# A change to a kernel

A Trainium2 kernel in raw Bass. Each change is traced through the code before it is run; then its result is given, and at the end why.

## The inputs

From the reference program:

~~~python
kernel_name = 'mk_xattn_ffn_d1_seqx_r8_14cac1'
~~~

The reference program's inputs, by name, type and shape:

~~~text
x: float32 [2, 256, 256]
ctx_512: float32 [2, 512, 64]
L0_xattn_Wq: float32 [2048, 256]
L0_xattn_w_kc_q: float32 [16, 128, 192]
L0_xattn_w_kc_kv: float32 [16, 128, 64]
L0_xattn_W_qr: float32 [16, 192, 64]
L0_xattn_W_kr: float32 [16, 64, 64]
L0_xattn_Wo: float32 [256, 2048]
L0_ffn_pweight: float32 [256, 256, 4]
L0_ffn_nweight: float32 [256, 256, 4]
L0_ffn_exps: float32 [4]
L0_ffn_bexps: float32 [4]
L0_ffn_mask_weight: float32 [4]
L0_ffn_scale: float32 [1]
L0_ffn_pbias: float32 [256, 4]
L0_ffn_nbias: float32 [256, 4]
L0_ffn_biasscale: float32 [1]
~~~

## The kernel

This version passes the check below. Lines that stand in the diff are not repeated here, as marked.

~~~python
from contextlib import ExitStack
import concourse.bass as bass
from concourse import mybir
from concourse.alu_op_type import AluOpType as ALU
import numpy as np
B, S, D = 2, 256, 256
L, DC = 512, 64
H, K, CQ, R = 16, 128, 192, 64
NB = 4
P = 128
TT = S // P
T = B * TT
LT = L // P
# ... lines 14 to 26 stand in the diff
    return STEPS * p + STEPS - 1 + b
def xattn_ffn_kernel(nc, x, ctx_512, Wq, w_kc_q, w_kc_kv, W_qr, W_kr, Wo, pweight, nweight, exps, bexps,
                     mask_weight, scale, pbias, nbias, biasscale, rope_cos, rope_sin, out):
    f32 = mybir.dt.float32
    f32r = mybir.dt.float32r
    ACT = mybir.ActivationFunctionType
    AX = mybir.AxisListType.X
    x_dram = x.rearrange("b (t p) d -> p (b t) d", p=P)
    out_dram = out.rearrange("b (t p) d -> p (b t) d", p=P)
    ctx_dram = ctx_512.rearrange("b (t p) d -> p (b t) d", p=P)
# ... lines 37 to 46 stand in the diff
    nb_dram = nbias.rearrange("(t o) n -> o t n", o=P)
    with ExitStack() as stack:
        def sb(name, shape, dt=f32):
            return stack.enter_context(nc.sbuf_tensor(name, shape, dt))
        def bank(name):
            return stack.enter_context(nc.psum_tensor(name, [P, 512], f32))
        def sem(name):
            return stack.enter_context(nc.semaphore(name))
        x_rows = sb("x_rows", [P, T, D])
        ctx_rows = sb("ctx_rows", [P, B * LT, DC])
# ... lines 57 to 67 stand in the diff
        nb = sb("nb", [P, DT, NB])
        bits = sb("bits", [P, 4, NB])
        mask_t = sb("mask_t", [P, NB])
        scales = sb("scales", [P, 2])
        ident = sb("ident", [P, P])
        neg_half = sb("neg_half", [P, T])
        stats = sb("stats", [P, T, 6])
        moments = sb("moments", [P, T, 2])
# ... lines 76 to 87 stand in the diff
        v = sb("v", [P, D])
        m_t = sb("m_t", [P, D])
        m = sb("m", [P, DT, 2 * DC])
        q_hl = sb("q_hl", [P, 2 * B, S], f32r)
        n_all = sb("n_all", [P, NP, D])
        neg_max = sb("neg_max", [P, TILES])
        row_sum = sb("row_sum", [P, TILES])
        row_inv = sb("row_inv", [P, TILES])
        probs = sb("probs", [P, TILES, L])
        probs_t = sb("probs_t", [P, B, LT, 2, S])
        ctx_t = sb("ctx_t", [P, NP, T * P])
        w_ffn = sb("w_ffn", [P, DT, D])
        w_ffn_t = sb("w_ffn_t", [P, DT, D])
        b_raw = sb("b_raw", [P, DT])
        b_col = sb("b_col", [P, DT])
        b_rows = sb("b_rows", [P, D])
        x2 = sb("x2", [P, T, D])
        x2b = sb("x2b", [P, T, D])
        h_t = sb("h_t", [P, 2, D])
        y = sb("y", [P, T, D])
        score_bank = [bank("score0"), bank("score1")]
# ... lines 109 to 115 stand in the diff
        zeros_made = sem("zeros_made")
        rstd_made = sem("rstd_made")
        dve_chain = sem("dve_chain")
        pool_chain = sem("pool_chain")
        act_chain = sem("act_chain")
# ... lines 121 to 129 stand in the diff
        work_made = sem("work_made")
        work_taken = sem("work_taken")
        q_hi_made = sem("q_hi_made")
        scored = sem("scored")
        max_made = sem("max_made")
        exp_made = sem("exp_made")
        inv_made = sem("inv_made")
        inv_seen = sem("inv_seen")
        norm_made = sem("norm_made")
        transposed = sem("transposed")
        probs_taken = sem("probs_taken")
        ctx_made = sem("ctx_made")
        ctx_taken = sem("ctx_taken")
        tanh_made = sem("tanh_made")
        ffn_w_made = sem("ffn_w_made")
        bias_made = sem("bias_made")
        ffn_w_transposed = sem("ffn_w_transposed")
        ffn_w_taken = sem("ffn_w_taken")
        bias_spread = sem("bias_spread")
        bias_taken = sem("bias_taken")
        attn_out = sem("attn_out")
        x2_made = sem("x2_made")
        h_transposed = sem("h_transposed")
        h_taken = sem("h_taken")
        ffn_out = sem("ffn_out")
        x2b_made = sem("x2b_made")
        y_made = sem("y_made")
        stored = sem("stored")
        block = stack.enter_context(nc.Block())
        @block.sync
# ... lines 160 to 195 stand in the diff
            def link(instruction):
                chain[0] += 1
                instruction.then_inc(pool_chain, 1)
                pool.wait_ge(pool_chain, chain[0])
            pool.memset(wkr[:], 0.0).then_inc(zeros_made, 1)
            link(pool.memset(neg_half[:], -0.5))
# ... lines 202 to 209 stand in the diff
                e = probs[:, j, :]
                pool.tensor_scalar(e, e, row_inv[:, j:j + 1], 1.0, ALU.mult, ALU.mult).then_inc(norm_made, 1)
# ... lines 212 to 230 stand in the diff
                act.dma_start(scales[:, n:n + 1], vec.rearrange("(a n) -> a n", a=1).broadcast_to([P, 1]))\
# ... lines 232 to 243 stand in the diff
                act.wait_ge(work_made, count)
                for h in range(2):
                    last = act.activation(q_hl[0:64, 2 * b + h, :], g[64 * h:64 * h + 64, 0:S], ACT.Copy)
                last.then_inc(q_hi_made, 1)
            def exponentials(t, j):
                act.wait_ge(max_made, t + 1)
                act.activation(probs[:, j, :], score_bank[j % 2][:], ACT.Exp, bias=neg_max[:, j:j + 1],
                               accum_out=row_sum[:, j:j + 1]).then_inc(exp_made, 1)
            def take_transposed(t, j):
                act.wait_ge(transposed, t + 1)
                b, h, tt = j // (2 * TT), j // TT % 2, j % TT
                act.activation(probs_t[:, b, :, h, tt * P:tt * P + P],
                               trans_bank[j % 2][:].rearrange("p (l t) -> p l t", l=LT),
                               ACT.Copy).then_inc(probs_taken, 1)
            def one_pair(i, first=False, last=False):
                for j in range(TILES):
# ... lines 260 to 283 stand in the diff
        @block.vector
        def _(dve):
            chain = [0]
            def link(instruction):
                chain[0] += 1
                instruction.then_inc(dve_chain, 1)
                dve.wait_ge(dve_chain, chain[0])
            def norm_stats(rows, t):
                link(dve.bn_stats(stats[:, t, :], rows[:, t, :]))
                link(dve.bn_aggr(moments[:, t, :], stats[:, t, :]))
            def norm_apply(rows, t, count):
# ... lines 295 to 336 stand in the diff
                for h in range(2):
                    last = dve.tensor_tensor(q_hl[64:128, 2 * b + h, :], g[64 * h:64 * h + 64, 0:S],
                                             q_hl[0:64, 2 * b + h, :].bitcast(f32), ALU.subtract)
                last.then_inc(work_taken, 1)
            def maxima(t, j):
                dve.wait_ge(scored, t + 1)
                dve.tensor_reduce(neg_max[:, j:j + 1], score_bank[j % 2][:], axis=AX, op=ALU.max,
                                  negate=True).then_inc(max_made, 1)
            def inverses(t, j):
                dve.wait_ge(exp_made, t + 1)
                dve.reciprocal(row_inv[:, j:j + 1], row_sum[:, j:j + 1]).then_inc(inv_made, 1)
            def take_ctx(i, b):
                dve.wait_ge(ctx_made, B * i + b + 1)
                dve.tensor_copy(ctx_t[:, bass.ds(i, 1), b * S:b * S + S].rearrange("q a s -> q (a s)"),
                                ctx_bank[:, 0:S]).then_inc(ctx_taken, 1)
            def ffn_weights(j):
                if j == 0:
                    dve.wait_ge(mask_made, 1)
                    link(dve.tensor_scalar(bits[:, 3, :], mask_t[:], 0.5, 0.5, ALU.mult, ALU.add))
                    link(dve.tensor_tensor(bits[:, 3, :], bits[:, 3, :], bits[:, 0, :], ALU.mult))
                    link(dve.tensor_scalar(bits[:, 3, :], bits[:, 3, :], scales[:, 0:1], 0.5, ALU.mult, ALU.mult))
                if j == 1:
                    link(dve.tensor_tensor(pb[:], pb[:], nb[:], ALU.subtract))
                    for t in range(DT):
                        last = dve.tensor_tensor(pb[:, t, :], pb[:, t, :], bits[:, 1, :], ALU.mult)
                    link(last)
                    link(dve.tensor_reduce(b_raw[:], pb[:], axis=AX, op=ALU.add))
                    link(dve.tensor_scalar(b_raw[:], b_raw[:], -1.0, 1.0, ALU.max, ALU.min))
                    link(dve.tensor_scalar(b_raw[:], b_raw[:], LEVELS, ROUND, ALU.mult, ALU.add))
                    link(dve.tensor_scalar(b_raw[:], b_raw[:], -ROUND, 1.0 / LEVELS, ALU.add, ALU.mult))
                    dve.tensor_scalar(b_col[:], b_raw[:], scales[:, 1:2], None, ALU.mult).then_inc(bias_made, 1)
                if j in (3, 5):
                    ot = (j - 3) // 2
                    dve.wait_ge(tanh_made, 2 * ot + 2)
                    link(dve.tensor_tensor(pw[:, ot, :], pw[:, ot, :], nw[:, ot, :], ALU.subtract))
                if j in (4, 6):
                    ot = (j - 4) // 2
                    w_bits = pw[:, ot, :].rearrange("o (i n) -> o i n", n=NB)
                    link(dve.tensor_scalar(w_ffn[:, ot, :], w_bits[:, :, 0], bits[:, 3, 0:1], None, ALU.mult))
                    for n in range(1, NB):
                        last = dve.scalar_tensor_tensor(w_ffn[:, ot, :], w_bits[:, :, n], bits[:, 3, n:n + 1],
                                                        w_ffn[:, ot, :], ALU.mult, ALU.add)
                        if n < NB - 1:
                            link(last)
                    last.then_inc(ffn_w_made, 1)
# ... lines 382 to 473 stand in the diff
                elif n == C_:
                    last = pe.transpose(g[:, 0:P], wkr_c[:, P:2 * P], ident[:])
                elif n == V_:
                    pe.wait_ge(ld_wq, 16 * (p + 1))
                    for h in range(2):
                        last = pe.matmul(g[64 * h:64 * h + 64, 0:D], c[:, h * R:h * R + R], wq[:, h, :],
                                         start=True, stop=True)
                elif n == MT_:
                    last = pe.matmul(g[:, 0:D], wkr_c[:, 0:P], v[:], start=True, stop=True)
                elif n == M_:
                    for t in range(DT):
                        last = pe.transpose(g[:, t * P:t * P + P], m_t[:, t * P:t * P + P], ident[:])
                last.then_inc(work_made, 1)
# ... lines 487 to 493 stand in the diff
                b, h, tt = j // (2 * TT), j // TT % 2, j % TT
                if j % (2 * TT) == 0:
                    pe.wait_ge(work_taken, q_count(i, b))
                pe.wait_ge(exp_made, t - 1)
                q = q_hl[:, 2 * b + h, tt * P:tt * P + P]
                pe.matmul(score_bank[j % 2][:], q, k_hi[:, b, :], start=True, stop=False)
                pe.matmul(score_bank[j % 2][:], q, k_lo[:, b, :], start=False, stop=True).then_inc(scored, 1)
            def transpose_probs(t, j, fresh=False):
                pe.wait_ge(norm_made, t + 1)
                if not fresh:
                    pe.wait_ge(probs_taken, t - 1)
                for lt in range(LT):
                    last = pe.transpose(trans_bank[j % 2][:, lt * P:lt * P + P],
                                        probs[:, j, lt * P:lt * P + P], ident[:])
                last.then_inc(transposed, 1)
            def contexts(i, b, fresh=False):
                pe.wait_ge(probs_taken, TILES * i + 2 * TT * (b + 1))
                if not fresh:
                    pe.wait_ge(ctx_taken, B * i + b)
                for lt in range(LT):
                    for h in range(2):
                        last = pe.matmul(ctx_bank[64 * h:64 * h + 64, 0:S],
                                         kv[:, b * LT + lt, h * DC:h * DC + DC], probs_t[:, b, lt, h, :],
                                         start=(lt == 0), stop=(lt == LT - 1))
                last.then_inc(ctx_made, 1)
# ... lines 519 to 541 stand in the diff
                        contexts(i, 0, fresh=first)
            def scores_first(j):
                if j == 0:
                    pe.wait_ge(work_taken, q_count(0, 0))
# ... lines 546 to 610 stand in the diff
def rope_tables():
    f = np.float32
    inv_freq = f(1.0) / np.power(10000.0, np.arange(0, DC, 2) / DC).astype(f)
    angle = np.arange(L, dtype=f)[:, None] * inv_freq[None, :]
    sin = np.repeat(np.sin(angle), 2, axis=-1)
    cos = np.repeat(np.cos(angle), 2, axis=-1)
    sin[:, :DC // 2] = -sin[:, :DC // 2]
    return cos.astype(f), sin.astype(f)
def kernel(**inputs):
    import concourse.bacc as _bacc
    from concourse.bass_utils import run_bass_kernel_spmd as _run
    nc = _bacc.Bacc("TRN2", target_bir_lowering=False, num_devices=1)
    cos, sin = rope_tables()
    given = [(name, np.ascontiguousarray(inputs[name])) for name in _INS] + [("rope_cos", cos), ("rope_sin", sin)]
    arrays, args = {}, []
    for name, a in given:
        arrays[f"in_{name}_dram"] = a
        args.append(nc.dram_tensor(f"in_{name}_dram", a.shape, mybir.dt.from_np(a.dtype), kind="ExternalInput").ap())
    args.append(nc.dram_tensor("out_0_dram", (B, S, D), mybir.dt.float32, kind="ExternalOutput").ap())
    xattn_ffn_kernel(nc, *args)
    r = _run(nc, [arrays], core_ids=[0])
    return r.results[0]["out_0_dram"]
~~~

## The check

Each version is built for the chip and then run in the instruction-level simulator with its race detector on. The run must end, and the outputs must be finite and agree with the reference within bounds. A version can fail by a data race, a semaphore race, a deadlock, NaN or inf, wrong values, a read of memory that it has not written, or a refusal by the build. The simulator fills memory that was never written with NaN and refuses most reads of bytes that still belong to an earlier tile.

## Change 1, to the kernel above

~~~diff
--- before.py
+++ after.py
@@ -14,13 +14,15 @@
 DT = D // P
 NP = H // 2
 QH = CQ // 2
+BK = 32
 TILES = B * 2 * TT
 LAG = 3
 EPS = 1e-5
 LEVELS = float(2 ** NB - 1)
 ROUND = 1.5 * 2.0 ** 23
-Q1, WKT_, WOT_, CT_, N_, C_, V_, MT_, M_, Q0 = range(10)
-STEPS = 10
+Q1, CT_, C_, V_, MT_, M_, N_, Q0 = range(8)
+STEPS = 8
+SLOT_OF = {CT_: 1, C_: 2, V_: 3, MT_: 4, M_: 5, N_: 5, Q0: 6}
 def step_count(p, n):
     return STEPS * p + n
 def q_count(p, b):
@@ -37,10 +39,10 @@
     cos_dram = rope_cos.rearrange("(t p) d -> p t d", p=P)
     sin_dram = rope_sin.rearrange("(t p) d -> p t d", p=P)
     wq_dram = Wq.rearrange("(h k) d -> k h d", k=K)
-    wk_dram = w_kc_q.rearrange("h k q -> k h q")
+    wk_dram = w_kc_q.rearrange("h (i r) (s j c) -> j r s (h i) c", r=BK, s=2, c=BK)
     wkv_dram = w_kc_kv.rearrange("h k d -> k h d")
-    wqr_dram = W_qr.rearrange("h (q s) r -> q h (s r)", s=2)
-    wo_dram = Wo.rearrange("(t o) k -> o t k", o=P)
+    wqr_dram = W_qr.rearrange("h (s q) r -> q (h s) r", s=2)
+    wo_dram = Wo.rearrange("(i r) (h j c) -> j r h i c", r=BK, j=K // BK, c=BK)
     pw_dram = pweight.rearrange("(t o) i n -> o t (i n)", o=P)
     nw_dram = nweight.rearrange("(t o) i n -> o t (i n)", o=P)
     pb_dram = pbias.rearrange("(t o) n -> o t n", o=P)
@@ -57,11 +59,11 @@
         cos = sb("cos", [P, LT, DC])
         sin = sb("sin", [P, LT, DC])
         wq = sb("wq", [P, 2, D])
-        wk = sb("wk", [P, 2, CQ])
+        wk = sb("wk", [QH, 2, 2 * K])
         wkv = sb("wkv", [P, 2, DC])
-        wqr = sb("wqr", [QH, 2, 2 * R])
+        wqr = sb("wqr", [QH, 4, R])
         wkr = sb("wkr", [P, P])
-        wo = sb("wo", [P, DT, 2 * K])
+        wo = sb("wo", [P, 2, D])
         pw = sb("pw", [P, DT, D * NB])
         nw = sb("nw", [P, DT, D * NB])
         pb = sb("pb", [P, DT, NB])
@@ -76,12 +78,12 @@
         var_eps = sb("var_eps", [P, T])
         rstd = sb("rstd", [P, T])
         xn = sb("xn", [P, T, D])
-        hq_t = sb("hq_t", [P, DT, T * P])
+        hq_t = sb("hq_t", [P, B, DT, S])
         rot = sb("rot", [P, B * LT, DC])
         kv = sb("kv", [P, B * LT, 2 * DC])
         k_hi = sb("k_hi", [P, B, L], f32r)
         k_lo = sb("k_lo", [P, B, L], f32r)
-        wk_t = sb("wk_t", [QH, 4, K])
+        wk_t = sb("wk_t", [QH, 2, 2 * K])
         wo_t = sb("wo_t", [P, 2, D])
         wkr_c = sb("wkr_c", [P, 2 * P])
         c = sb("c", [P, 2 * R])
@@ -109,7 +111,8 @@
         trans_bank = [bank("trans0"), bank("trans1")]
         ctx_bank = bank("ctxb")
         work = [bank("work0"), bank("work1")]
-        ld_x, ld_ctx, ld_rope, ld_small, ld_ffn = (sem("ld_" + s) for s in ("x", "ctx", "rope", "small", "ffn"))
+        ld_rope, ld_small, ld_ffn = (sem("ld_" + s) for s in ("rope", "small", "ffn"))
+        ld_x, ld_ctx = ([sem(f"ld_{s}{b}") for b in range(B)] for s in ("x", "ctx"))
         ld_wq, ld_wk, ld_wkv, ld_wqr, ld_wkr, ld_wo = (
             sem("ld_" + s) for s in ("wq", "wk", "wkv", "wqr", "wkr", "wo"))
         ident_made = sem("ident_made")
@@ -121,9 +124,11 @@
         mask_made = sem("mask_made")
         var_made = sem("var_made")
         xn_made = sem("xn_made")
+        wk_turned = sem("wk_turned")
+        wo_turned = sem("wo_turned")
         hq_transposed = sem("hq_transposed")
         hq_taken = sem("hq_taken")
-        kv_made = sem("kv_made")
+        kv_made = [sem(f"kv_made{b}") for b in range(B)]
         k_transposed = sem("k_transposed")
         k_hi_made = sem("k_hi_made")
         k_taken = sem("k_taken")
@@ -160,36 +165,76 @@
         def _(sp):
             def pair_of(dram, p):
                 return dram[:, bass.ds(2 * p, 2), :]
-            def load_pair(p, first=False):
-                def free(n):
-                    if not first:
-                        sp.wait_ge(work_made, step_count(p - 1, n))
-                free(WKT_)
-                sp.dma_start(wk[:], pair_of(wk_dram, p)).then_inc(ld_wk, 16)
-                free(WOT_)
-                sp.dma_start(wo[:], wo_dram[:, :, bass.ds(2 * K * p, 2 * K)]).then_inc(ld_wo, 16)
-                free(CT_)
-                sp.dma_start(wqr[:], pair_of(wqr_dram, p)).then_inc(ld_wqr, 16)
+            def load_keys_side(p, first=False):
+                if not first:
+                    sp.wait_ge(wk_turned, p)
+                for j in range(QH // BK):
+                    sp.dma_start(wk[j * BK:j * BK + BK, :, :].rearrange("r s (i c) -> r s i c", c=BK),
+                                 wk_dram[j, :, :, bass.ds(8 * p, 8), :]).then_inc(ld_wk, 16)
+                if not first:
+                    sp.wait_ge(work_made, step_count(p - 1, CT_))
+                sp.dma_start(wqr[:], wqr_dram[:, bass.ds(4 * p, 4), :]).then_inc(ld_wqr, 16)
                 if first:
                     sp.wait_ge(zeros_made, 1)
                 for h in range(2):
                     sp.dma_start(wkr[64 * h:64 * h + 64, 64 * h:64 * h + 64],
                                  W_kr[bass.ds(2 * p + h, 1), :, :].rearrange("h d r -> (h d) r"))\
                       .then_inc(ld_wkr, 16)
-                free(N_)
+            def load_rest(p, first=False):
+                if not first:
+                    sp.wait_ge(wo_turned, p)
+                for j in range(K // BK):
+                    for h in range(2):
+                        sp.dma_start(wo[j * BK:j * BK + BK, h, :].rearrange("r (i c) -> r i c", c=BK),
+                                     wo_dram[j, :, bass.ds(2 * p + h, 1), :, :].rearrange("r h i c -> r (h i) c"))\
+                          .then_inc(ld_wo, 16)
+                if not first:
+                    sp.wait_ge(work_made, step_count(p - 1, V_))
+                sp.dma_start(wq[:], pair_of(wq_dram, p)).then_inc(ld_wq, 16)
+                if not first:
+                    sp.wait_ge(work_made, step_count(p - 1, N_))
                 sp.dma_start(wkv[:], pair_of(wkv_dram, p)).then_inc(ld_wkv, 16)
-                free(V_)
-                sp.dma_start(wq[:], pair_of(wq_dram, p)).then_inc(ld_wq, 16)
-            sp.dma_start(x_rows[:], x_dram).then_inc(ld_x, 16)
-            load_pair(0, first=True)
+            load_keys_side(0, first=True)
+            for b in range(B):
+                sp.dma_start(x_rows[:, b * TT:b * TT + TT, :], x_dram[:, b * TT:b * TT + TT, :])\
+                  .then_inc(ld_x[b], 16)
+            load_rest(0, first=True)
             sp.dma_start(pw[:], pw_dram).then_inc(ld_ffn, 16)
             sp.dma_start(nw[:], nw_dram).then_inc(ld_ffn, 16)
             with sp.Fori(1, NP) as p:
-                load_pair(p)
+                load_keys_side(p)
+                load_rest(p)
             for t in range(T):
                 sp.wait_ge(y_made, t + 1)
                 sp.dma_start(out_dram[:, t, :], y[:, t, :]).then_inc(stored, 16)
             sp.wait_ge(stored, 16 * T)
+        def projected(t):
+            return work[t // TT][:, t % TT * D:t % TT * D + D]
+        def step_target(p, n):
+            g = work[n % 2]
+            return {
+                CT_: (wkr_c[:], g[:, 0:2 * P]),
+                C_: (c[:], g[:, 0:P]),
+                V_: (v[:], g[:, 0:D]),
+                MT_: (m_t[:], g[:, 0:D]),
+                M_: (m[:].rearrange("q t d -> q (t d)"), g[:, 0:D]),
+                N_: (n_all[:, bass.ds(p, 1), :].rearrange("q a d -> q (a d)"), g[:, 0:D]),
+            }[n]
+        def rope(eng, b, sem_of, count):
+            half = DC // 2
+            rows = slice(b * LT, b * LT + LT)
+            def chained(instruction):
+                count[0] += 1
+                instruction.then_inc(sem_of, 1)
+                eng.wait_ge(sem_of, count[0])
+            eng.wait_ge(ld_ctx[b], 16)
+            eng.tensor_tensor(rot[:, rows, 0:half], ctx_rows[:, rows, half:DC], sin[:, :, 0:half], ALU.mult)
+            chained(eng.tensor_tensor(rot[:, rows, half:DC], ctx_rows[:, rows, 0:half], sin[:, :, half:DC], ALU.mult))
+            chained(eng.tensor_tensor(ctx_rows[:, rows, :], ctx_rows[:, rows, :], cos[:], ALU.mult))
+            for side in range(2):
+                last = eng.tensor_tensor(kv[:, rows, side * DC:side * DC + DC], ctx_rows[:, rows, :],
+                                         rot[:, rows, :], ALU.add)
+            last.then_inc(kv_made[b], 1)
         @block.gpsimd
         def _(pool):
             chain = [0]
@@ -202,8 +247,12 @@
             link(pool.memset(ident[:], 0.0))
             pool.affine_select(out=ident[:], in_=ident[:], compare_op=ALU.not_equal, fill=1.0, base=0,
                                pattern=[[-1, P]], channel_multiplier=1).then_inc(ident_made, 1)
-            pool.wait_ge(var_made, 1)
-            pool.tensor_tensor(rstd[:], var_eps[:], neg_half[:], ALU.pow).then_inc(rstd_made, 1)
+            for b in range(B):
+                pool.wait_ge(var_made, b + 1)
+                pool.tensor_tensor(rstd[:, b * TT:b * TT + TT], var_eps[:, b * TT:b * TT + TT],
+                                   neg_half[:, 0:TT], ALU.pow).then_inc(rstd_made, 1)
+            pool.wait_ge(ld_rope, 32)
+            rope(pool, 1, pool_chain, chain)
             def normalise(t, j):
                 pool.wait_ge(inv_made, t + 1)
                 pool.sem_inc(inv_seen, 1)
@@ -212,19 +261,23 @@
             with pool.Fori(0, NP) as i:
                 for j in range(TILES):
                     normalise(TILES * i + j, j)
-            for t in range(T):
-                pool.wait_ge(var_made, t + 2)
-                pool.tensor_tensor(rstd[:, t:t + 1], var_eps[:, t:t + 1], neg_half[:, t:t + 1],
-                                   ALU.pow).then_inc(rstd_made, 1)
-                if t == 0:
+            for pair in range(T // TT):
+                tiles = range(pair * TT, pair * TT + TT)
+                for t in tiles:
+                    pool.wait_ge(var_made, B + t + 1)
+                    pool.tensor_tensor(rstd[:, t:t + 1], var_eps[:, t:t + 1], neg_half[:, t:t + 1],
+                                       ALU.pow).then_inc(rstd_made, 1)
+                if pair == 0:
                     pool.wait_ge(bias_taken, 1)
-                pool.wait_ge(x2_made, t + 1)
-                pool.tensor_tensor(x2b[:, t, :], x2[:, t, :], b_rows[:], ALU.add).then_inc(x2b_made, 1)
+                for t in tiles:
+                    pool.wait_ge(x2_made, t + 1)
+                    pool.tensor_tensor(x2b[:, t, :], x2[:, t, :], b_rows[:], ALU.add).then_inc(x2b_made, 1)
         @block.scalar
         def _(act):
-            act.dma_start(ctx_rows[:], ctx_dram).then_inc(ld_ctx, 16)
+            act.dma_start(ctx_rows[:, 0:LT, :], ctx_dram[:, 0:LT, :]).then_inc(ld_ctx[0], 16)
             act.dma_start(cos[:], cos_dram).then_inc(ld_rope, 16)
             act.dma_start(sin[:], sin_dram).then_inc(ld_rope, 16)
+            act.dma_start(ctx_rows[:, LT:2 * LT, :], ctx_dram[:, LT:2 * LT, :]).then_inc(ld_ctx[1], 16)
             for n, vec in enumerate((exps, bexps, mask_weight)):
                 act.dma_start(bits[:, n, :], vec.rearrange("(a n) -> a n", a=1).broadcast_to([P, NB])).then_inc(ld_small, 16)
             for n, vec in enumerate((scale, biasscale)):
@@ -232,12 +285,15 @@
                    .then_inc(ld_small, 16)
             act.dma_start(pb[:], pb_dram).then_inc(ld_small, 16)
             act.dma_start(nb[:], nb_dram).then_inc(ld_small, 16)
-            act.wait_ge(ld_small, 16 * 7)
-            act.activation(mask_t[:], bits[:, 2, :], ACT.Tanh, scale=0.5).then_inc(mask_made, 1)
-            for n in range(DT):
-                act.wait_ge(hq_transposed, n + 1)
-                act.activation(hq_t[:, n, :], score_bank[n][:], ACT.Copy).then_inc(hq_taken, 1)
-            for b in range(B):
+            def take_step(n):
+                act.wait_ge(work_made, step_count(0, n))
+                to, what = step_target(0, n)
+                act.activation(to, what, ACT.Copy).then_inc(work_taken, 1)
+            def take_hq(b):
+                act.wait_ge(hq_transposed, b + 1)
+                act.activation(hq_t[:, b, :, :].rearrange("p t s -> p (t s)"), score_bank[b][:], ACT.Copy)\
+                   .then_inc(hq_taken, 1)
+            def k_high(b):
                 act.wait_ge(k_transposed, b + 1)
                 act.activation(k_hi[:, b, :], trans_bank[b][:], ACT.Copy).then_inc(k_hi_made, 1)
             def q_high(count, b, g):
@@ -260,24 +316,39 @@
                     exponentials(TILES * i + j, j)
                     if j == 0:
                         q_high(q_count(i, 1), 1, work[Q1 % 2])
-                    if j == 6 and not last:
+                    if j == SLOT_OF[Q0] and not last:
                         q_high(q_count(i + 1, 0), 0, work[Q0 % 2])
                     if j >= LAG or not first:
                         take_transposed(TILES * i + j - LAG, (j - LAG) % TILES)
+                    if first and j == 2:
+                        k_high(1)
+                    if last and j == 0:
+                        act.wait_ge(ld_small, 16 * 7)
+                        act.activation(mask_t[:], bits[:, 2, :], ACT.Tanh, scale=0.5).then_inc(mask_made, 1)
                     if last and 1 <= j <= 4:
                         if j == 1:
                             act.wait_ge(ld_ffn, 32)
                         w, ot = (pw, nw)[(j - 1) % 2], (j - 1) // 2
                         act.activation(w[:, ot, :], w[:, ot, :], ACT.Tanh, scale=0.5).then_inc(tanh_made, 1)
+            take_step(CT_)
+            k_high(0)
+            take_step(C_)
+            take_hq(0)
+            for n in (V_, MT_, M_):
+                take_step(n)
+            take_hq(1)
+            take_step(N_)
             q_high(q_count(0, 0), 0, work[Q0 % 2])
             one_pair(0, first=True)
             with act.Fori(1, NP - 1) as i:
                 one_pair(i)
             one_pair(NP - 1, last=True)
-            for j in range(TILES - LAG, TILES):
+            take_transposed(TILES * NP - 3, TILES - 3)
+            act.wait_ge(ffn_w_transposed, 1)
+            act.activation(w_ffn_t[:].rearrange("p t d -> p (t d)"), score_bank[0][:], ACT.Copy)\
+               .then_inc(ffn_w_taken, 1)
+            for j in (TILES - 2, TILES - 1):
                 take_transposed(TILES * (NP - 1) + j, j)
-            act.wait_ge(ffn_w_transposed, 1)
-            act.activation(w_ffn_t[:].rearrange("p t d -> p (t d)"), work[0][:], ACT.Copy).then_inc(ffn_w_taken, 1)
             for t in range(T):
                 act.wait_ge(h_transposed, t + 1)
                 act.activation(h_t[:, t % 2, :], trans_bank[t % 2][:, 0:D], ACT.Copy).then_inc(h_taken, 1)
@@ -295,42 +366,34 @@
                 dve.wait_ge(rstd_made, count)
                 dve.tensor_scalar(xn[:, t, :], rows[:, t, :], moments[:, t, 0:1], rstd[:, t:t + 1],
                                   ALU.subtract, ALU.mult).then_inc(xn_made, 1)
-            dve.wait_ge(ld_x, 16)
-            for t in range(T):
-                norm_stats(x_rows, t)
-            dve.tensor_scalar(var_eps[:], moments[:, :, 1], EPS, None, ALU.add).then_inc(var_made, 1)
-            dve.wait_ge(ld_ctx, 16)
-            dve.wait_ge(ld_rope, 32)
-            half = DC // 2
-            for b in range(B):
-                rows = slice(b * LT, b * LT + LT)
-                dve.tensor_tensor(rot[:, rows, 0:half], ctx_rows[:, rows, half:DC], sin[:, :, 0:half], ALU.mult)
-                link(dve.tensor_tensor(rot[:, rows, half:DC], ctx_rows[:, rows, 0:half], sin[:, :, half:DC],
-                                       ALU.mult))
-                link(dve.tensor_tensor(ctx_rows[:, rows, :], ctx_rows[:, rows, :], cos[:], ALU.mult))
-                for side in range(2):
-                    last = dve.tensor_tensor(kv[:, rows, side * DC:side * DC + DC], ctx_rows[:, rows, :],
-                                             rot[:, rows, :], ALU.add)
-                last.then_inc(kv_made, 1)
-            for t in range(T):
-                norm_apply(x_rows, t, 1)
-            for b in range(B):
+            def turn_wk(p):
+                dve.wait_ge(ld_wk, 16 * (QH // BK) * (p + 1))
+                dve.transpose(wk_t[:], wk[:]).then_inc(wk_turned, 1)
+            def turn_wo(p):
+                dve.wait_ge(ld_wo, 16 * 2 * (K // BK) * (p + 1))
+                dve.transpose(wo_t[:], wo[:]).then_inc(wo_turned, 1)
+            def first_stats(b):
+                dve.wait_ge(ld_x[b], 16)
+                for t in range(b * TT, b * TT + TT):
+                    norm_stats(x_rows, t)
+                dve.tensor_scalar(var_eps[:, b * TT:b * TT + TT], moments[:, b * TT:b * TT + TT, 1], EPS, None,
+                                  ALU.add).then_inc(var_made, 1)
+            def k_low(b):
                 dve.wait_ge(k_hi_made, b + 1)
                 dve.tensor_tensor(k_lo[:, b, :], trans_bank[b][:], k_hi[:, b, :].bitcast(f32),
                                   ALU.subtract).then_inc(k_taken, 1)
+            turn_wk(0)
+            first_stats(0)
+            dve.wait_ge(ld_rope, 32)
+            rope(dve, 0, dve_chain, chain)
+            first_stats(1)
+            for t in range(T):
+                norm_apply(x_rows, t, t // TT + 1)
+            turn_wo(0)
+            k_low(0)
             def take_step(p, n):
-                g = work[n % 2]
                 dve.wait_ge(work_made, step_count(p, n))
-                to, what = {
-                    WKT_: (wk_t[:].rearrange("q s k -> q (s k)"), g[0:QH, :]),
-                    WOT_: (wo_t[:].rearrange("k h d -> k (h d)"), g[:]),
-                    CT_: (wkr_c[:], g[:, 0:2 * P]),
-                    N_: (n_all[:, bass.ds(p, 1), :].rearrange("q a d -> q (a d)"), g[:, 0:D]),
-                    C_: (c[:], g[:, 0:P]),
-                    V_: (v[:], g[:, 0:D]),
-                    MT_: (m_t[:], g[:, 0:D]),
-                    M_: (m[:].rearrange("q t d -> q (t d)"), g[:, 0:D]),
-                }[n]
+                to, what = step_target(p, n)
                 dve.tensor_copy(to, what).then_inc(work_taken, 1)
             def q_low(p, b, g):
                 dve.wait_ge(q_hi_made, 2 * p + b + 1)
@@ -382,92 +445,90 @@
             def one_pair(i, first=False, last=False):
                 for j in range(TILES):
                     maxima(TILES * i + j, j)
+                    if j >= 1 or not first:
+                        inverses(TILES * i + j - 1, (j - 1) % TILES)
                     if j == 0:
                         q_low(i, 1, work[Q1 % 2])
+                    if first and j == 2:
+                        k_low(1)
                     if not last:
-                        if j in (1, 2):
-                            take_step(i + 1, (WOT_, N_)[j - 1])
-                        if j == 6:
+                        if j == 0:
+                            turn_wk(i + 1)
+                        if j == 4:
+                            turn_wo(i + 1)
+                        for n in range(CT_, Q0):
+                            if SLOT_OF[n] == j:
+                                take_step(i + 1, n)
+                        if j == SLOT_OF[Q0]:
                             q_low(i + 1, 0, work[Q0 % 2])
-                    if j >= 1 or not first:
-                        inverses(TILES * i + j - 1, (j - 1) % TILES)
-                    if not last and j < 6:
-                        take_step(i + 1, (WKT_, CT_, C_, V_, MT_, M_)[j])
                     if j == LAG and not first:
                         take_ctx(i - 1, 1)
                     if j == 4 + LAG:
                         take_ctx(i, 0)
                     if last:
                         ffn_weights(j)
-            for n in range(WKT_, Q0):
-                take_step(0, n)
             q_low(0, 0, work[Q0 % 2])
             one_pair(0, first=True)
             with dve.Fori(1, NP - 1) as i:
                 one_pair(i)
             one_pair(NP - 1, last=True)
             inverses(TILES * NP - 1, TILES - 1)
-            dve.wait_ge(bias_spread, 1)
-            dve.tensor_copy(b_rows[:], work[1][:, 0:D]).then_inc(bias_taken, 1)
-            take_ctx(NP - 1, 1)
             def residual(t):
-                dve.wait_ge(attn_out, t + 1)
-                dve.tensor_tensor(x2[:, t, :], score_bank[t % 2][:, 0:D], x_rows[:, t, :], ALU.add)\
+                dve.wait_ge(attn_out, TT * (t // TT + 1))
+                dve.tensor_tensor(x2[:, t, :], projected(t), x_rows[:, t, :], ALU.add)\
                    .then_inc(x2_made, 1)
                 dve.wait_ge(x2_made, t + 1)
                 norm_stats(x2, t)
                 dve.tensor_scalar(var_eps[:, t:t + 1], moments[:, t, 1:2], EPS, None, ALU.add)\
                    .then_inc(var_made, 1)
-                norm_apply(x2, t, t + 2)
+                norm_apply(x2, t, B + t + 1)
             def finish(t):
                 dve.wait_ge(ffn_out, t + 1)
                 dve.wait_ge(x2b_made, t + 1)
-                dve.tensor_tensor(y[:, t, :], work[t % 2][:, 0:D], x2b[:, t, :], ALU.add).then_inc(y_made, 1)
+                dve.tensor_tensor(y[:, t, :], score_bank[t % 2][:, 0:D], x2b[:, t, :], ALU.add).then_inc(y_made, 1)
             residual(0)
+            residual(1)
+            dve.wait_ge(bias_spread, 1)
+            dve.tensor_copy(b_rows[:], score_bank[1][:, 0:D]).then_inc(bias_taken, 1)
+            take_ctx(NP - 1, 1)
+            finish(0)
+            residual(2)
+            residual(3)
             for t in range(1, T):
-                residual(t)
-                finish(t - 1)
-            finish(T - 1)
+                finish(t)
         @block.tensor
         def _(pe):
             pe.wait_ge(ident_made, 1)
-            for b in range(B):
-                pe.wait_ge(kv_made, b + 1)
+            def transpose_keys(b):
+                pe.wait_ge(kv_made[b], 1)
                 for lt in range(LT):
                     last = pe.transpose(trans_bank[b][:, lt * P:lt * P + P], kv[:, b * LT + lt, :], ident[:])
                 last.then_inc(k_transposed, 1)
-            pe.wait_ge(xn_made, T)
-            for n in range(DT):
-                for t in range(T):
-                    last = pe.transpose(score_bank[n][:, t * P:t * P + P], xn[:, t, n * P:n * P + P], ident[:])
+            def transpose_input(b):
+                pe.wait_ge(xn_made, TT * (b + 1))
+                for n in range(DT):
+                    for t in range(TT):
+                        last = pe.transpose(score_bank[b][:, n * S + t * P:n * S + t * P + P],
+                                            xn[:, b * TT + t, n * P:n * P + P], ident[:])
                 last.then_inc(hq_transposed, 1)
             def prepare(p, n, first=False):
                 g = work[n % 2]
-                needs_last = n in (V_, MT_, M_)
-                if not (first and n < 3) or needs_last:
-                    pe.wait_ge(work_taken, step_count(p, n) - (1 if needs_last else 2))
-                if n == WKT_:
-                    pe.wait_ge(ld_wk, 16 * (p + 1))
-                    for h in range(2):
-                        for s in range(2):
-                            last = pe.transpose(g[0:QH, (2 * h + s) * K:(2 * h + s + 1) * K], wk[:, h, s::2],
-                                                ident[:])
-                elif n == WOT_:
-                    pe.wait_ge(ld_wo, 16 * (p + 1))
-                    for h in range(2):
-                        for t in range(DT):
-                            last = pe.transpose(g[:, h * D + t * P:h * D + t * P + P], wo[:, t, h * K:h * K + K],
-                                                ident[:])
-                elif n == CT_:
+                if n in (C_, V_, MT_, M_):
+                    pe.wait_ge(work_taken, step_count(p, n) - 1)
+                elif not first or n >= 3:
+                    pe.wait_ge(work_taken, step_count(p, n) - 2)
+                if n == CT_:
                     pe.wait_ge(ld_wkr, 32 * (p + 1))
                     pe.transpose(g[:, 0:P], wkr[:], ident[:])
                     pe.wait_ge(ld_wqr, 16 * (p + 1))
+                    pe.wait_ge(wk_turned, p + 1)
                     for s in range(2):
                         for h in range(2):
-                            last = pe.matmul(g[64 * h:64 * h + 64, P:P + K], wqr[:, h, s * R:s * R + R],
-                                             wk_t[:, 2 * h + s, :], start=(s == 0), stop=(s == 1))
+                            last = pe.matmul(g[64 * h:64 * h + 64, P:P + K], wqr[:, 2 * h + s, :],
+                                             wk_t[:, s, h * K:h * K + K], start=(s == 0), stop=(s == 1))
                 elif n == N_:
                     pe.wait_ge(ld_wkv, 16 * (p + 1))
+                    pe.wait_ge(wo_turned, p + 1)
                     for h in range(2):
                         last = pe.matmul(g[64 * h:64 * h + 64, 0:D], wkv[:, h, :], wo_t[:, h, :],
                                          start=True, stop=True)
@@ -487,7 +548,7 @@
             def queries(p, b, n):
                 pe.wait_ge(work_taken, q_count(p, b) - 1)
                 for t in range(DT):
-                    last = pe.matmul(work[n % 2][:, 0:S], m[:, t, :], hq_t[:, t, b * S:b * S + S],
+                    last = pe.matmul(work[n % 2][:, 0:S], m[:, t, :], hq_t[:, b, t, :],
                                      start=(t == 0), stop=(t == DT - 1))
                 last.then_inc(work_made, 1)
             def scores(i, t, j):
@@ -519,23 +580,29 @@
             def one_pair(i, first=False, last=False):
                 for j in range(TILES):
                     t = TILES * i + j
-                    if first and j == 0:
-                        pe.wait_ge(k_taken, B)
+                    if first and j in (0, 2 * TT):
+                        pe.wait_ge(k_taken, j // (2 * TT) + 1)
                     if first and j < 2:
                         scores_first(j)
                     else:
                         scores(i, t, j)
                     if j == 0:
                         queries(i, 1, Q1)
+                    if first and j == 2:
+                        transpose_keys(1)
                     if not last:
-                        if j in (1, 2):
-                            prepare(i + 1, (WOT_, N_)[j - 1])
-                        if j == 6:
-                            queries(i + 1, 0, Q0)
+                        for n in range(CT_, Q0):
+                            if SLOT_OF[n] == j:
+                                prepare(i + 1, n)
                     if j >= LAG or not first:
                         transpose_probs(t - LAG, (j - LAG) % TILES, fresh=first and j < LAG + 2)
-                    if not last and j < 6:
-                        prepare(i + 1, (WKT_, CT_, C_, V_, MT_, M_)[j])
+                    if not last and j == SLOT_OF[Q0]:
+                        queries(i + 1, 0, Q0)
+                    if last and j >= 1:
+                        if j == 1:
+                            pe.wait_ge(work_taken, q_count(i, 1))
+                        for t_q in range(T):
+                            project(t_q, j - 1)
                     if j == LAG and not first:
                         contexts(i - 1, 1)
                     if j == 4 + LAG:
@@ -546,65 +613,71 @@
                 q = q_hl[:, 0, j * P:j * P + P]
                 pe.matmul(score_bank[j][:], q, k_hi[:, 0, :], start=True, stop=False)
                 pe.matmul(score_bank[j][:], q, k_lo[:, 0, :], start=False, stop=True).then_inc(scored, 1)
-            for n in range(WKT_, Q0):
+            def project(t, p):
+                last = pe.matmul(projected(t), ctx_t[:, p, t * P:t * P + P], n_all[:, p, :],
+                                 start=(p == 0 and t % TT == 0), stop=(p == NP - 1), skip_group_check=True)
+                if p == NP - 1:
+                    last.then_inc(attn_out, 1)
+            prepare(0, CT_, first=True)
+            transpose_keys(0)
+            prepare(0, C_, first=True)
+            transpose_input(0)
+            for n in (V_, MT_, M_):
                 prepare(0, n, first=True)
-            pe.wait_ge(hq_taken, DT)
+            transpose_input(1)
+            prepare(0, N_, first=True)
+            pe.wait_ge(hq_taken, 1)
             queries(0, 0, Q0)
             one_pair(0, first=True)
             with pe.Fori(1, NP - 1) as i:
                 one_pair(i)
             one_pair(NP - 1, last=True)
-            for j in range(TILES - LAG, TILES - 1):
-                transpose_probs(TILES * (NP - 1) + j, j)
-            pe.wait_ge(ffn_w_made, DT)
-            pe.wait_ge(work_taken, q_count(NP - 1, 1))
-            for it in range(DT):
-                for ot in range(DT):
-                    last = pe.transpose(work[0][:, it * D + ot * P:it * D + ot * P + P],
-                                        w_ffn[:, ot, it * P:it * P + P], ident[:])
-            last.then_inc(ffn_w_transposed, 1)
-            pe.wait_ge(bias_made, 1)
-            for ot in range(DT):
-                last = pe.matmul(work[1][:, ot * P:ot * P + P], b_col[:, ot:ot + 1].broadcast_to([P, P]), ident[:],
-                                 start=True, stop=True)
-            last.then_inc(bias_spread, 1)
-            transpose_probs(TILES * NP - 1, TILES - 1)
-            def project(t):
-                if t >= 2:
-                    pe.wait_ge(x2_made, t - 1)
-                for p in range(NP):
-                    last = pe.matmul(score_bank[t % 2][:, 0:D], ctx_t[:, p, t * P:t * P + P], n_all[:, p, :],
-                                     start=(p == 0), stop=(p == NP - 1))
-                last.then_inc(attn_out, 1)
-            def ffn(t):
+            def transpose_hidden(t):
                 pe.wait_ge(xn_made, T + t + 1)
-                if t == 0:
-                    pe.wait_ge(probs_taken, TILES * NP)
                 if t >= 2:
                     pe.wait_ge(h_taken, t - 1)
                 for n in range(DT):
                     last = pe.transpose(trans_bank[t % 2][:, n * P:n * P + P], xn[:, t, n * P:n * P + P], ident[:])
                 last.then_inc(h_transposed, 1)
+            def ffn(t):
                 pe.wait_ge(h_taken, t + 1)
-                if t == 0:
-                    pe.wait_ge(ffn_w_taken, 1)
-                    pe.wait_ge(bias_taken, 1)
                 if t >= 2:
                     pe.wait_ge(y_made, t - 1)
                 for n in range(DT):
-                    last = pe.matmul(work[t % 2][:, 0:D], h_t[:, t % 2, n * P:n * P + P], w_ffn_t[:, n, :],
+                    last = pe.matmul(score_bank[t % 2][:, 0:D], h_t[:, t % 2, n * P:n * P + P], w_ffn_t[:, n, :],
                                      start=(n == 0), stop=(n == DT - 1))
                 last.then_inc(ffn_out, 1)
+            transpose_probs(TILES * NP - 3, TILES - 3)
             pe.wait_ge(ctx_taken, B * NP - 1)
-            project(0)
+            for t in range(TT):
+                project(t, NP - 1)
+            pe.wait_ge(ffn_w_made, DT)
+            pe.wait_ge(exp_made, TILES * NP)
+            for it in range(DT):
+                for ot in range(DT):
+                    last = pe.transpose(score_bank[0][:, it * D + ot * P:it * D + ot * P + P],
+                                        w_ffn[:, ot, it * P:it * P + P], ident[:])
+            last.then_inc(ffn_w_transposed, 1)
+            transpose_probs(TILES * NP - 2, TILES - 2)
+            pe.wait_ge(bias_made, 1)
+            for ot in range(DT):
+                last = pe.matmul(score_bank[1][:, ot * P:ot * P + P], b_col[:, ot:ot + 1].broadcast_to([P, P]),
+                                 ident[:], start=True, stop=True)
+            last.then_inc(bias_spread, 1)
+            transpose_probs(TILES * NP - 1, TILES - 1)
             contexts(NP - 1, 1)
-            project(1)
+            for t in range(TT):
+                transpose_hidden(t)
+            pe.wait_ge(ffn_w_taken, 1)
+            ffn(0)
             pe.wait_ge(ctx_taken, B * NP)
-            for t in range(2, T):
-                ffn(t - 2)
-                project(t)
-            ffn(T - 2)
-            ffn(T - 1)
+            for t in range(TT, T):
+                project(t, NP - 1)
+            pe.wait_ge(bias_taken, 1)
+            ffn(1)
+            for t in range(TT, T):
+                transpose_hidden(t)
+                ffn(t)
 _INS = ["x", "ctx_512", "L0_xattn_Wq", "L0_xattn_w_kc_q", "L0_xattn_w_kc_kv", "L0_xattn_W_qr", "L0_xattn_W_kr",
         "L0_xattn_Wo", "L0_ffn_pweight", "L0_ffn_nweight", "L0_ffn_exps", "L0_ffn_bexps", "L0_ffn_mask_weight",
         "L0_ffn_scale", "L0_ffn_pbias", "L0_ffn_nbias", "L0_ffn_biasscale"]
~~~

### Trace

1. Hunks in order.
 - Constants: `BK = 32`; eight steps Q1=0, CT=1, C=2, V=3, MT=4, M=5, N=6, Q0=7; `SLOT_OF` table.
 - DRAM views of wk, wqr and wo; tiles wk, wk_t [96,2,256], wqr [96,4,64], wo [128,2,256], hq_t [P,B,DT,S].
 - Semaphores: ld_x, ld_ctx and kv_made become one per batch; wk_turned and wo_turned are new.
 - SP: load_keys_side and load_rest. Helpers: projected, step_target, rope.
 - Pool: rstd per batch, rope for batch 1, tail by pairs.
 - ACT: prologue take_step, take_hq, k_high; mask moved; tail order.
 - DVE: turn_wk and turn_wo replace PE transposes; slots; tail.
 - PE: prologue order, key transposes of batch 1 in slot 2, projection accumulated in work banks during the last pair, tail in score banks.

2. Does the block transpose give the right matrix? The load puts `w_kc_q[h, 32i+r, 96s+32j+c]` at wk[32j+r, s, 32(4h+i)+c]. DVE transposes each 32×32 block in place of the grid, as the Trainium skill states for VectorE. So wk_t[32j+c, s, 128h+32i+r] holds that value, which is [q, s, h·K+k]. PE reads `wk_t[:, s, h * K:h * K + K]` against `wqr[:, 2 * h + s, :]`, loaded as "(s q)" with the same q. These match. For wo, wo_t[32j+c, h, 32i+r] = Wo[32i+r, 128h+32j+c], the old [k, h, o]. These match too.

3. Are the new DMA shapes legal? wk: source [32,2,8,32] against destination [32,2,8,32], partitions in dim 0. The (h i) merge holds, since 4·32·192 is the h stride. wo is split per head, giving [32,8,32]. The wk source stays four-dimensional and nothing in it merges, while earlier loads had three dimensions. The Trainium skill does not say that a four-dimensional plain copy is refused. This remains an uncertainty.

4. Load counts. wk has 3 DMAs per pair, wait `16 * (QH // BK) * (p + 1)` = 48(p+1). wo has 8, wait 128(p+1). wkr has 2, wait 32(p+1). SP reissues only after wk_turned, wo_turned or the CT step, so each wait needs the full sum with no later DMA in flight.

5. Is wk_t overwritten under CT? turn_wk(1) runs in DVE slot 0 of pair 0, after `dve.wait_ge(scored, t + 1)`; PE issues that score after CT(0), and matmuls complete in order. For later pairs CT(i) precedes the scores of pair i in the same way. wo_t is read by N(i) in the previous pair, and turn_wo(i+1) is in slot 4. Both are ordered.

6. Step counting. work_made after CT(0) is 1, after N 6, after Q0 7, after Q1 8, after CT(1) 9, which is 8p+n throughout. work_taken gets ACT increments 1 to 6, then DVE from 7. Could the two engines race on it? `queries(0,0,Q0)` waits for 6 before making Q0, so DVE's increment 7 follows all of ACT's. CT(1) waits 7, which covers Q0's use of work[1]. N waits step−2, so MT has left work[0]. M and N share slot 5 in order. Q1 waits for Q0's 7, which also covers N on work[0].

7. Prologue. hq_t[:,1] is needed by Q1, yet PE waits only `hq_taken, 1`. ACT runs take_hq(1) before take_step(N), and work_taken 6 needs N, so it is ordered. The score banks are first overwritten after work_taken 7, later still. ACT and PE order agrees: CT, keys 0, C, hq 0, V, MT, M, hq 1, N. DVE gives wk_turned, var_made 1, kv_made[0], var_made 2, xn, wo_turned, k_low(0); Pool gives rstd between. No cycle appears, since Pool's rope comes after both rstd and needs only loads.

8. Rope on Pool: SBUF operands only, chain counts continue from `chain`. Each core reads only its own partitions, so the cross-core hazard of consecutive Pool instructions does not arise. `rows` differ between engines, and cos and sin are only read.

9. Batch 1 keys: PE transposes into trans1 in slot 2, ACT and DVE take them in the same slot. The next write of trans1 is probs 1 at slot 4, fresh, without a probs_taken wait. The line `if first and j in (0, 2 * TT)` waits k_taken 2 at the head of slot 4. That covers it. trans0 at slot 3 is covered by k_taken 1.

10. Projection. In the last pair at j=1, `pe.wait_ge(work_taken, q_count(i, 1))` frees both work banks. At j, p=j−1. `start=(p == 0 and t % TT == 0)` clears the bank's bits once; t=1 finds clear bits and overwrites columns 256:512, then both accumulate. Two groups share a bank under the disjoint-column idiom that the Trainium skill's PSUM page gives.

11. Is ctx_t[:,6] complete at j=7? No direct wait: contexts(6,1) waited only 13, and take_ctx(6,1) gives 14. But `scores` at t=63 waits exp_made 62, thus the exponential of j=5, thus max_made from DVE's slot 5, which follows take_ctx(6,1) in slot 3 on DVE's strict FIFO. It is ordered through ACT. For p≤5, contexts(6,0) waited 12.

12. Tail. p=7 for t=0,1 waits ctx_taken 15. exp_made 64 frees the score banks. probs 62 needs probs_taken 61 and 63 needs 62; ACT has taken 61 (count 62) before its ffn weight copy, so neither blocks. contexts(7,1) waits 64. DVE does residual 0 and 1 after attn_out 2, then the bias, take_ctx, finish(0). ffn(0) needs ffn_w_taken; Pool needs bias_taken, already given. attn_out 4 follows ctx_taken 16. ffn(2) waits y_made 1, ffn(3) waits 2; residual 2 and 3 need neither. `attn_out, TT * (t // TT + 1)` stops DVE reading a bank that PE is still writing. rstd counts are 3 to 6, matching B+t+1.

13. mask_t in slot 0 of the last pair: seven loads, 112; DVE waits mask_made after q_low, and ACT reaches it after q_high. No cycle. SBUF growth is 512 bytes for wk.

14. Weighing: no race, cycle or value error follows from the lines. The riskiest access is projection p=6 at j=7, closed by `pe.wait_ge(exp_made, t - 1)`; what remains open is a build refusal of the four-dimensional wk load. The forecast is a pass.

Verdict before the run: it passes the check (chance of passing: 70 in 100).

### Result

The version passed the check.

## Why change 1 passed

A near version failed with a data race:

~~~text
PsumBankConflict: PSUM bank conflict (core 0): DVE READ(work0) and the earlier PE WRITE(work0) both use PSUM bank 5, partitions 0-31, and nothing orders them: the earlier instruction is PE instruction #678 and engine DVE is only synchronized with PE instructions through #677.
Prior Instruction I-1334 :  PE Matmult out=[dt.float32@work0_set+256:[[512, 128], [1, 256]]] in=[dt.float32@n_all_set+1792:[[2048, 128], [1, 256]], dt.float32@ctx_t_set+3712:[[4096, 128], [1, 128]]] start_tensor_calc=False stop_tensor_calc=True tile_size=(128, 128) tile_position=(0, 0)  update:S[attn_out]++1
[cut]
~~~

From that version to this one:

~~~diff
--- before.py
+++ after.py
@@ -262,12 +262,15 @@
                 for j in range(TILES):
                     normalise(TILES * i + j, j)
-            for t in range(T):
-                pool.wait_ge(var_made, B + t + 1)
-                pool.tensor_tensor(rstd[:, t:t + 1], var_eps[:, t:t + 1], neg_half[:, t:t + 1],
-                                   ALU.pow).then_inc(rstd_made, 1)
-                if t == 0:
+            for pair in range(T // TT):
+                tiles = range(pair * TT, pair * TT + TT)
+                for t in tiles:
+                    pool.wait_ge(var_made, B + t + 1)
+                    pool.tensor_tensor(rstd[:, t:t + 1], var_eps[:, t:t + 1], neg_half[:, t:t + 1],
+                                       ALU.pow).then_inc(rstd_made, 1)
+                if pair == 0:
                     pool.wait_ge(bias_taken, 1)
-                pool.wait_ge(x2_made, t + 1)
-                pool.tensor_tensor(x2b[:, t, :], x2[:, t, :], b_rows[:], ALU.add).then_inc(x2b_made, 1)
+                for t in tiles:
+                    pool.wait_ge(x2_made, t + 1)
+                    pool.tensor_tensor(x2b[:, t, :], x2[:, t, :], b_rows[:], ALU.add).then_inc(x2b_made, 1)
         @block.scalar
         def _(act):
@@ -472,5 +475,5 @@
             inverses(TILES * NP - 1, TILES - 1)
             def residual(t):
-                dve.wait_ge(attn_out, t + 1)
+                dve.wait_ge(attn_out, TT * (t // TT + 1))
                 dve.tensor_tensor(x2[:, t, :], projected(t), x_rows[:, t, :], ALU.add)\
                    .then_inc(x2_made, 1)
~~~

The tightest place is the shared projection bank. `projected(t)` puts t=0 and t=1 in `work[0]` at columns 0 and 256, and t=2 and t=3 in `work[1]`. PE issues the closing p=7 matmuls for t=0 and t=1 back to back, and each increments `attn_out`. The first increment therefore says nothing about the second matmul, which is still writing the same bank.

The near version waited `attn_out, t + 1`, so `residual(0)` could start at 1. The message names that pair: a DVE read of work0 against a PE Matmult at work0+256. Its operand offsets n_all+1792 = 7·256 and ctx_t+3712 = 7·512+128 identify p=7, t=1. DVE was synchronized through #677 and the writer is #678.

The rule is that two engines on one PSUM bank and quadrant need an order even when their columns differ. The message applies it, and the PSUM page agrees, giving `PSUM_COLLISION` on the chip (not run). `dve.wait_ge(attn_out, TT * (t // TT + 1))` gives 2 for t=0 and t=1, and 4 for t=2 and t=3, so each read follows both writers of its bank. The Pool hunk removes a different fault, which the message does not report: in the near version Pool waited `bias_taken` before the `rstd` of t=1, while DVE gives `bias_taken` only after `residual(1)`, which waits `rstd_made` 4, a cycle.

Accumulation is safe as well: only `p == 0 and t % TT == 0` starts, and the paired groups use disjoint columns, as the PSUM page requires.

The trace in hindsight. The forecast was right. Step 12 decided it: it quotes `attn_out, TT * (t // TT + 1)` as stopping DVE from reading a bank that PE still writes, exactly the pair in the near version's message. Step 14 ranked another access, p=6 at j=7, as riskiest; its chain through `exp_made` 62 recounts correctly. One clause is false: step 3 says that nothing in the wk source merges, but its r step of 192 is the s count 2 times the s step 96, so r and s do merge there. The recounted values include 48 and 128 for the load waits, `work_taken` 6 then 7, `ctx_taken` 13, 14, 15 and 16, and 512 bytes of SBUF growth. Step 3's doubt about the four-dimensional load is settled for this build by the pass; the chip was not run.

To carry over. When two accumulation groups are packed into one PSUM bank and quadrant, check that a reader on another engine is ordered against the writes of every group there, not only against those of the group whose columns it reads.
